# A change to a kernel

A Trainium2 kernel in raw Bass for eight cores. Each change is traced through the code before it is run; then its result is given, and at the end why.

## The inputs

The reference program's inputs, by name, type and shape, before any split over the cores:

~~~text
L0_attn_x: float32 [8, 4096, 1024]
L0_attn_W: float32 [1024, 1024]
L0_attn_b: float32 [1024]
L0_ffn_w1: float32 [4096, 1024]
L0_ffn_b1: float32 [4096]
L0_ffn_w2: float32 [1024, 4096]
L0_ffn_b2: float32 [1024]
L1_attn_Wk: float32 [1024, 1024]
L1_attn_Wv: float32 [1024, 1024]
L1_attn_Wo: float32 [1024, 1024]
L1_attn_freqs: float32 [1024]
L1_ffn_W_in: float32 [2040, 1024]
L1_ffn_b_in: float32 [2040]
L1_ffn_W_out: float32 [1024, 2040]
~~~

## The kernel

This version passes the check below. Parts that the changes do not touch are left out, as marked.

~~~python
import contextlib
import math
import numpy as np
import ml_dtypes
import concourse.bass as bass
import concourse.mybir as mybir
from concourse.bass_utils import run_bass_kernel_spmd
F32 = mybir.dt.float32
BF16 = mybir.dt.bfloat16
I32 = mybir.dt.int32
F8 = mybir.dt.float8e4
AF = mybir.ActivationFunctionType
ALU = mybir.AluOpType
AX = mybir.AxisListType
D = 1024
T = 4096
NKT = 8
NTT = 32
NCH = 8
TREE_DEPTH = 7
TREE_PAR = 8
N_NODES = 255
N_INNER = 127
NTILE = 2 * TREE_PAR
TWO_PI = 6.283185307179586
C1 = float(np.float32(6.28125))
C2 = float(np.float32(TWO_PI - 6.28125))
C3 = float(np.float32(TWO_PI - 6.28125 - float(np.float32(TWO_PI - 6.28125))))
INV2PI = float(np.float32(1.0 / TWO_PI))
HALF_PI = float(np.float32(math.pi / 2))
PI_F = float(np.float32(math.pi))
TWOPI_F = float(np.float32(TWO_PI))
# ... lines 33 to 35 left out
def _tree_slots():
    src = np.full(NTILE * 128, -1, dtype=np.int64)
# ... lines 38 to 43 left out
def _tree_paths():
    inner = np.zeros((128, 128), dtype=np.float32)
    leaf = np.zeros((128, 128), dtype=np.float32)
    need = np.zeros((128, 2), dtype=np.float32)
    for n in range(N_NODES):
        c, mat, col, which = n, inner, n, 0
        if n >= N_INNER:
            mat, col, which = leaf, n - N_INNER, 1
# ... lines 52 to 115 left out
        self.nc, self.es, self.block = nc, es, block
# ... lines 117 to 119 left out
def barrier(ctx):
    bl = ctx.block
    ctx.bars += 1
    n = ctx.bars
    def meet(me):
        def prog(eng):
            eng.nop().then_inc(ctx.bar[me], 1)
            for other in range(5):
                if other != me:
                    eng.wait_ge(ctx.bar[other], n)
        return prog
    bl.sync(meet(0))
    bl.tensor(meet(1))
    bl.vector(meet(2))
    bl.scalar(meet(3))
    bl.gpsimd(meet(4))
# ... lines 136 to 152 left out
def stage_attn(ctx, x_dram, xn_dram, e_dram, x1p_dram):
    nc, bl, es = ctx.nc, ctx.block, ctx.es
    base = (nc.sbuf_base + 31) // 32 * 32
    K = 1024
    def at(name, cols, dtype, off):
        return nc.alloc_sbuf_tensor_at("at_" + name, [128, cols], dtype, offset=base + off)
# ... lines 159 to 162 left out
    xn = at("xn", 2 * D, BF16, 160 * K)
# ... lines 164 to 172 left out
    ident = at("ident", 128, BF16, 198 * K + 2304)
# ... lines 174 to 189 left out
    def sem(name):
        return es.enter_context(nc.semaphore("at_" + name))
    es_ps = contextlib.ExitStack()
    pfe = [es_ps.enter_context(nc.psum_tensor("at_fe%d" % b, [128, 1024], F32)) for b in range(2)]
    ptx = [es_ps.enter_context(nc.psum_tensor("at_tx%d" % b, [128, 512], F32)) for b in range(2)]
    ptf = [es_ps.enter_context(nc.psum_tensor("at_tf%d" % b, [128, 512], F32)) for b in range(2)]
# ... lines 196 to 209 left out
    pe_mr, pe_t, pe_z, pe_c = sem("pe_mr"), sem("pe_t"), sem("pe_z"), sem("pe_c")
    act_sq, act_fe, act_tf = sem("act_sq"), sem("act_fe"), sem("act_tf")
    act_mr, act_x = sem("act_mr"), sem("act_x")
    dve_st, dve_ag, dve_rs, dve_n, dve_tx = sem("dve_st"), sem("dve_ag"), sem("dve_rs"), sem("dve_n"), sem("dve_tx")
    dve_mx, dve_cm, dve_ct, dve_nm, dve_dg = sem("dve_mx"), sem("dve_cm"), sem("dve_ct"), sem("dve_nm"), sem("dve_dg")
    dve_sub, dve_te, dve_z, dve_zr = sem("dve_sub"), sem("dve_te"), sem("dve_z"), sem("dve_zr")
    dve_inv, dve_o, dve_1 = sem("dve_inv"), sem("dve_o"), sem("dve_1")
    gp_0, gp_band, gp_b = sem("gp_0"), sem("gp_band"), sem("gp_b")
    N_C = 5
    n_half = 2 * _sb(7, 7) + 2
    def bands(a, b, r):
        lo = (4 * a + r) * 128 - 9 - 512 * b
        c0, c1 = max(lo, 0), min(lo + 146, 512)
# ... lines 223 to 314 left out
    def pe_prog(tensor):
        def turn_x(i):
# ... lines 317 to 319 left out
            dst = ptx[i % 2].bitcast(BF16)
# ... lines 321 to 324 left out
        def turn_f(i):
# ... lines 326 to 328 left out
            dst = ptf[i % 2].bitcast(BF16)
# ... lines 330 to 347 left out
        def turn_a(s, pos, h):
# ... lines 349 to 356 left out
            dst = ptx[u % 2].bitcast(BF16)
# ... lines 358 to 449 left out
    def act_prog(scalar):
# ... lines 451 to 474 left out
        def weigh(s, pos):
            g = 8 * s + pos
            t, turned = FILL[s][pos]
            if turned:
# ... lines 479 to 488 left out
                for r in range(4):
                    ins = scalar.activation(out=a16[:, (ri % 2) * 2048 + r * 512:(ri % 2) * 2048 + (r + 1) * 512],
                                            in_=ein[g % 3][:, r * 512:(r + 1) * 512], func=AF.Exp,
                                            bias=nm[:, 4 * s + r:4 * s + r + 1],
# ... lines 493 to 508 left out
        for q in range(NCH):
            for j in range(NKT):
                u = use_f(q, j)
                scalar.wait_ge(pe_f, 8 * q + j + 1)
                scalar.activation(out=fC[:, q * 4096 + j * 512:q * 4096 + (j + 1) * 512], in_=bank(u), func=AF.Identity,
                                  bias=bcol[:, j:j + 1]).then_inc(act_fe, 1)
# ... lines 515 to 533 left out
    def dve_prog(vector):
# ... lines 535 to 719 left out
        for s in range(NCH):
# ... lines 721 to 731 left out
            for _, kind, n in sorted(order):
                if kind == 1:
                    rows(4 * s + n)
                elif s + 1 < NCH:
                    item(s + 1, n)
                    after(s + 1, n - 1)
            if s + 1 < NCH:
                after(s + 1, 7)
# ... lines 740 to 749 stand in the diff
    sw2 = at("sw2", NTT * 1024, F8, 32 * K)
    wst = at("wst", 4 * 4096, BF16, 64 * K)
    xc = at("xc", 2 * NKT * 512, BF16, 128 * K)
    hC = at("hC", NTT * 512, BF16, 144 * K)
    xo = at("xo", 4 * D, F32, 176 * K)
    a2 = at("a2", D, F32, 192 * K)
    xnb = at("xnb", 2 * D, BF16, 196 * K)
    xs = at("xs", 2 * D, BF16, 200 * K)
    ident = at("ident", 128, BF16, 204 * K)
    ones = at("ones", 128, F32, 204 * K + 256)
# ... lines 760 to 766 left out
    def sem(name):
        return es.enter_context(nc.semaphore("ff_" + name))
    es_ps = contextlib.ExitStack()
    ph = [es_ps.enter_context(nc.psum_tensor("ff_ph%d" % b, [128, 512], F32)) for b in range(2)]
    pt = [es_ps.enter_context(nc.psum_tensor("ff_pt%d" % b, [128, 512], F32)) for b in range(2)]
    po = [es_ps.enter_context(nc.psum_tensor("ff_po%d" % b, [128, 1024], F32)) for b in range(2)]
# ... lines 773 to 777 left out
    st_x = [sem("st_x%d" % b) for b in range(4)]
    st_n = [sem("st_n%d" % b) for b in range(2)]
    pe_a, pe_h, pe_o, pe_t = sem("pe_a"), sem("pe_h"), sem("pe_o"), sem("pe_t")
    act_s, act_h = sem("act_s"), sem("act_h")
    dve_0, dve_1, dve_2, dve_a1, dve_a2 = sem("dve_0"), sem("dve_1"), sem("dve_2"), sem("dve_a1"), sem("dve_a2")
    dve_o, dve_x, dve_b, dve_g = sem("dve_o"), sem("dve_x"), sem("dve_b"), sem("dve_g")
    dve_p, dve_i, dve_n, dve_t, act_q = sem("dve_p"), sem("dve_i"), sem("dve_n"), sem("dve_t"), sem("act_q")
    xn_src = xn_dram.rearrange("p (k t) -> p k t", k=NKT)
    xn1_out = xn1_dram.rearrange("p (k t) -> p k t", k=NKT)
    def sync_prog(sync):
        d = ctx.t
        def load_xc(q):
            sync.dma_start(out=xc[:, (q % 2) * 4096:(q % 2 + 1) * 4096].rearrange("p (k t) -> p k t", k=NKT),
# ... lines 791 to 803 stand in the diff
                sync.dma_start(out=xn1_out[:, :, j * 128:(j + 1) * 128],
                               in_=xs[:, (j % 2) * D:(j % 2 + 1) * D].rearrange("p (k t) -> p k t", k=NKT)).then_inc(st_n[j % 2], 16)
                if j + 4 < NTT:
# ... lines 807 to 821 stand in the diff
        for c in range(16):
            if c >= 4:
                gpsimd.wait_ge(act_s, c - 3)
            w = wst[:, (c % 4) * 4096:(c % 4 + 1) * 4096]
            if c < 8:
                gpsimd.dma_start(out=w.rearrange("p (k n) -> p k n", k=NKT),
                                 in_=d["d_w1T"].rearrange("(k p) n -> p k n", p=128)[:, :, c * 512:(c + 1) * 512]).then_inc(ld_w1[c], 16)
# ... lines 829 to 834 stand in the diff
            tensor.wait_ge(dve_n, i + 1)
            if i >= 2:
                tensor.wait_ge(dve_t, i - 1)
            else:
                tensor.wait_ge(dve_a2, 1)
            dst = pt[i % 2].bitcast(BF16)
            for k in range(NKT):
                ins = tensor.transpose(dst[:, k * 128:(k + 1) * 128],
                                       xnb[:, (i % 2) * D + k * 128:(i % 2) * D + (k + 1) * 128], ident[:])
            ins.then_inc(pe_t, 1)
        tensor.wait_ge(dve_0, 1)
        tensor.wait_ge(ld_c, 32)
        for q in range(NCH):
# ... lines 848 to 867 left out
            for s in range(4):
                i = 4 * q + s
                if i >= 2:
                    tensor.wait_ge(dve_o, i - 1)
                for n in range(2):
                    for j in range(NTT):
                        if s == 0 and n == 0:
                            if q == 0 and j % 4 == 0:
                                tensor.wait_ge(act_s, 8 + j // 4 + 1)
                            if j == 0 or j >= NTT - 2:
                                tensor.wait_ge(act_h, NTT * q + max(j + 1, NTT - 2))
                        ins = tensor.matmul(po[i % 2][:, n * 512:(n + 1) * 512],
                                            hC[:, j * 512 + s * 128:j * 512 + (s + 1) * 128],
                                            sw2[:, j * 1024 + n * 512:j * 1024 + (n + 1) * 512],
                                            start=(j == 0), stop=(j == NTT - 1))
                    if s == 0 and n == 0 and q:
                        turn(i - 1)
                ins.then_inc(pe_o, 1)
                if i == 0:
                    tensor.wait_ge(dve_2, 8)
                    tensor.wait_ge(dve_a1, 8)
                    for n in range(2):
                        ins = tensor.matmul(pt[n][:], ones[:], sum2[:, n * 512:(n + 1) * 512], start=True, stop=True)
# ... lines 891 to 897 stand in the diff
            scalar.wait_ge(ld_w1[c], 16)
            scalar.wait_ge(dve_1, c + 1)
            scalar.activation(out=sw1[:].rearrange("p (k n) -> p k n", k=NKT)[:, :, c * 512:(c + 1) * 512],
                              in_=wst[:, (c % 4) * 4096:(c % 4 + 1) * 4096].rearrange("p (k n) -> p k n", k=NKT), func=AF.Sign, saturate=False).then_inc(act_s, 1)
        def gelu(q, j):
            r = NTT * q + j
            scalar.wait_ge(pe_h, r + 1)
            if q == 0 and j % 4 == 0:
                scalar.wait_ge(dve_a1, j // 4 + 1)
            if q and j == 0:
                scalar.wait_ge(pe_o, 4 * q)
            scalar.activation(out=hC[:, j * 512:(j + 1) * 512], in_=ph[r % 2][:], func=AF.Gelu,
                              scale=a1[:, j:j + 1], bias=b1[:, j:j + 1]).then_inc(act_h, 1)
        def root(i):
# ... lines 912 to 917 stand in the diff
        for c in range(8):
            if c + 1 < 8:
                sign1(c + 1)
            for j in range(4):
                gelu(0, 4 * c + j)
        for c in range(8):
            scalar.wait_ge(ld_w2[c], 16)
            scalar.wait_ge(dve_2, c + 1)
            scalar.activation(out=sw2[:, c * 4096:(c + 1) * 4096], in_=wst[:, (c % 4) * 4096:(c % 4 + 1) * 4096], func=AF.Sign, saturate=False).then_inc(act_s, 1)
        for q in range(NCH):
            if q:
# ... lines 929 to 934 stand in the diff
    bl.scalar(act_prog)
    def dve_prog(vector):
        def size1(c):
            vector.wait_ge(ld_w1[c], 16)
            if c >= 2:
                vector.wait_ge(pe_a, c - 1)
            vector.tensor_reduce(out=sum1[:, (c % 2) * 512:(c % 2 + 1) * 512],
                                 in_=wst[:, (c % 4) * 4096:(c % 4 + 1) * 4096].rearrange("p (k n) -> p n k", k=NKT),
                                 op=ALU.add, axis=AX.X, apply_absolute_value=True).then_inc(dve_1, 1)
        def alpha1(c):
            vector.wait_ge(pe_a, c + 1)
            vector.tensor_scalar(out=a1[:, 4 * c:4 * c + 4], in0=pt[0][:, 0:4], scalar1=1.0 / D, scalar2=None,
                                 op0=ALU.mult).then_inc(dve_a1, 1)
        def size2(c):
            vector.wait_ge(ld_w2[c], 16)
            w = wst[:, (c % 4) * 4096:(c % 4 + 1) * 4096].rearrange("p (j n) -> p n j", j=4)
            if c == 0:
                vector.tensor_reduce(out=sum2[:], in_=w, op=ALU.add, axis=AX.X, apply_absolute_value=True).then_inc(dve_2, 1)
            else:
                vector.wait_ge(dve_2, c)
                vector.tensor_reduce(out=a2[:], in_=w, op=ALU.add, axis=AX.X, apply_absolute_value=True).then_inc(dve_p, 1)
# ... lines 956 to 971 left out
        def keep(i):
            vector.wait_ge(pe_t, i + 1)
            if i >= 2:
                vector.wait_ge(st_n[i % 2], 16 * (i // 2))
            vector.tensor_copy(out=xs[:, (i % 2) * D:(i % 2 + 1) * D], in_=pt[i % 2].bitcast(BF16)[:]).then_inc(dve_t, 1)
        def normalize(i):
            x = xo[:, (i % 4) * D:(i % 4 + 1) * D]
            c = st[:, (i % 2) * 16:(i % 2 + 1) * 16]
            vector.wait_ge(act_q, i + 1)
            vector.reciprocal(out=c[:, 15:16], in_=c[:, 14:15]).then_inc(dve_i, 1)
            vector.wait_ge(dve_i, i + 1)
            if i >= 2:
# ... lines 984 to 994 stand in the diff
            if i and i % 4 == 0:
                keep(i - 1)
            elif i % 4 >= 2:
                keep(i - 2)
# ... lines 999 to 1001 left out
            vector.tensor_add(out=x, in0=po[i % 2][:], in1=x).then_inc(dve_o, 1)
            vector.wait_ge(dve_o, i + 1)
            vector.bn_stats(out=c[:, 0:6], in_=x[:, 0:512])
            vector.bn_stats(out=c[:, 6:12], in_=x[:, 512:1024]).then_inc(dve_x, 1)
            vector.wait_ge(dve_x, i + 1)
            vector.bn_aggr(out=c[:, 12:14], in_=c[:, 0:12]).then_inc(dve_b, 1)
            if i % 4 != 3 or i == NTT - 1:
# ... lines 1009 to 1075 stand in the diff
        sync.dma_start(
            out=xn[:, b * NKT * 512:(b + 1) * NKT * 512].rearrange("p (k t) -> p k t", k=NKT),
# ... lines 1078 to 1097 stand in the diff
                sync.wait_ge(dve_ev, i + 1)
                sync.dma_start(out=out_dram[i * 128:(i + 1) * 128, :], in_=xo[:, s * D:(s + 1) * D]).then_inc(st_out[s], 16)
            if q + 1 < NCH:
                for s in range(4):
                    i = 4 * (q + 1) + s
                    sync.wait_ge(st_out[s], 16 * (q + 1))
                    sync.dma_start(out=xo[:, s * D:(s + 1) * D], in_=x1_dram[i * 128:(i + 1) * 128, :]).then_inc(ld_x1[s], 16)
        for s in range(4):
# ... lines 1106 to 1123 stand in the diff
                n = 4 * q + h
                pe_, qe_ = ends[:, 0, :, 511], ends[:, 1, :, 511]
                cl, sl = rot[:, 2 * h:2 * h + 2], rot[:, 8 + 2 * h:8 + 2 * h + 2]
                gpsimd.wait_ge(dve_s, 4 * n + 4)
                if n == 0:
                    gpsimd.wait_ge(act_t, 9)
                if n:
                    gpsimd.wait_ge(gp_c, n)
                gpsimd.tensor_mul(out=cprod[:, 0:2], in0=pe_, in1=cl).then_inc(gp_x, 1)
                gpsimd.tensor_mul(out=cprod[:, 2:4], in0=qe_, in1=sl).then_inc(gp_x, 1)
                gpsimd.tensor_mul(out=cprod[:, 4:6], in0=qe_, in1=cl).then_inc(gp_x, 1)
                gpsimd.tensor_mul(out=cprod[:, 6:8], in0=pe_, in1=sl).then_inc(gp_x, 1)
                gpsimd.wait_ge(gp_x, 5 * n + 4)
                gpsimd.tensor_add(out=carry[:, 2 * h:2 * h + 2], in0=cprod[:, 0:2], in1=cprod[:, 2:4]).then_inc(gp_x, 1)
                gpsimd.tensor_sub(out=carry[:, 8 + 2 * h:8 + 2 * h + 2], in0=cprod[:, 4:6], in1=cprod[:, 6:8]).then_inc(gp_c, 1)
    bl.gpsimd(pool_prog)
    def pe_prog(tensor):
        def v_tiles(q):
            tensor.wait_ge(ld_xn[q % 2], 16 * (q // 2 + 1))
            if q == 0:
                tensor.wait_ge(ld_wv, 16)
            x0 = (q % 2) * NKT * 512
            for k in range(NKT):
                if k >= 4:
# ... lines 1148 to 1158 stand in the diff
            for p in range(TREE_PAR):
                for half in range(2):
                    j = 2 * p + half
                    if q == 0 and j % 4 == 0:
                        tensor.wait_ge(ld_win[j // 4], 16)
                    if j >= 4:
                        tensor.wait_ge(act_s, NTILE * q + j - 3)
                    else:
                        tensor.wait_ge(act_v, 8 * q + 4 + j + 1)
                    for c in range(NKT):
                        ins = tensor.matmul(ps[j % 4][:], win[:, c * 2048 + j * 128:c * 2048 + (j + 1) * 128],
                                            xn[:, x0 + c * 512:x0 + (c + 1) * 512], start=(c == 0), stop=(c == NKT - 1))
                    ins.then_inc(pe_l, 1)
                tensor.wait_ge(dve_dec, 8 * q + p + 1)
                for half in range(2):
                    if p:
# ... lines 1175 to 1180 stand in the diff
                v_tiles(q + 1)
# ... lines 1182 to 1187 stand in the diff
                if i >= 2:
                    tensor.wait_ge(dve_ev, i - 1)
                dst = po if s % 2 == 0 else pm
                for n in range(2):
                    for j in range(NTILE):
                        tensor.matmul(dst[:, n * 512:(n + 1) * 512],
                                      msk[:, j * 512 + s * 128:j * 512 + (s + 1) * 128],
                                      wout[:, j * 1024 + n * 512:j * 1024 + (n + 1) * 512], start=(j == 0), stop=False)
                    if s == 0 and n == 0:
                        tensor.wait_ge(dve_r, 4 * (q + 1))
                    r0 = (q % 2) * NKT * 512
                    for k in range(NKT):
                        ins = tensor.matmul(dst[:, n * 512:(n + 1) * 512],
                                            rr[:, r0 + k * 512 + s * 128:r0 + k * 512 + (s + 1) * 128],
                                            wo[:, k * 1024 + n * 512:k * 1024 + (n + 1) * 512], start=False, stop=(k == NKT - 1))
# ... lines 1203 to 1224 stand in the diff
                if q and k % 2 == 0:
                    scalar.wait_ge(dve_q, 4 * (q - 1) + k // 2 + 1)
                scalar.copy(out=vv[:, k * 512:(k + 1) * 512], in_=ps[k % 4][:]).then_inc(act_v, 1)
        v_evict(0)
        for q in range(NCH):
            for j in range(NTILE):
                if j % 2 == 0:
                    scalar.wait_ge(dve_dec, 8 * q + j // 2 + 1)
                else:
                    scalar.wait_ge(pe_l, NTILE * q + j + 1)
                if j >= 4:
# ... lines 1236 to 1312 stand in the diff
            vector.wait_ge(ld_x1[s], 16 * (i // 4 + 1))
            vector.tensor_add(out=xo[:, s * D:(s + 1) * D], in0=(po if s % 2 == 0 else pm)[:],
                              in1=xo[:, s * D:(s + 1) * D]).then_inc(dve_ev, 1)
        def masks(q, p):
            for half in range(2):
                j = 2 * p + half
                vector.wait_ge(pe_m, NTILE * q + j + 1)
                vector.wait_ge(act_s, NTILE * q + j + 1)
# ... lines 1321 to 1328 stand in the diff
                if p >= 2:
                    vector.wait_ge(pe_m, NTILE * q + 2 * (p - 2) + 2)
                elif q:
                    vector.wait_ge(pe_m, NTILE * (q - 1) + 2 * (6 + p) + 2)
                j = 2 * p
                vector.tensor_scalar(out=dec[:, (p % 2) * 512:(p % 2 + 1) * 512], in0=ps[j % 4][:],
# ... lines 1335 to 1341 stand in the diff
                if h:
                    evict(4 * q + h - 1)
            evict(4 * q + 3)
    bl.vector(dve_prog)
IN_NAMES = ["Wn", "w1T", "w2T", "WvT", "WoT", "WinT", "WoutT", "ident", "identf", "eps_col", "b_col", "b1_col", "fr_col",
            "band", "b2_row", "iota512_row", "paths", "need", "halfpi", "bin_col"]
# ... lines 1348 to 1354 left out
def build():
    nc = bass.Bass("TRN2", target_bir_lowering=False)
    es = contextlib.ExitStack()
    with es:
        dram = {}
        for nm in IN_NAMES:
            shape, dt = CONST_SPECS[nm]
            dram["d_" + nm] = nc.dram_tensor(nm, shape, dt, kind="ExternalInput").ap()
        dram["d_x"] = nc.dram_tensor("x", [T, D], F32, kind="ExternalInput").ap()
        for nm, (shape, dt) in HBM_T.items():
            dram["d_" + nm] = nc.dram_tensor(nm, shape, dt, kind="Internal").ap()
        dram["d_out"] = nc.dram_tensor("out", [T, D], F32, kind="ExternalOutput").ap()
        block = es.enter_context(nc.Block())
        ctx = Ctx(nc, es, block)
# ... lines 1369 to 1376 stand in the diff
def kernel(**inputs):
    common, per_core = host_prep(inputs)
    if not _BUILT:
        _BUILT.append(build())
# ... lines 1381 to 1383 left out
~~~

## The check

Each version is built for the chip and then run in the instruction-level simulator with its race detector on. The run must end, and the outputs must be finite and agree with the reference within bounds. A version can fail by a data race, a semaphore race, a deadlock, NaN or inf, wrong values, a read of memory that it has not written, or a refusal by the build. The simulator fills memory that was never written with NaN and refuses most reads of bytes that still belong to an earlier tile.

## Change 1, to the kernel above

~~~diff
--- before.py
+++ after.py
@@ -740,10 +740,56 @@
             rows(4 * s + 3)
     bl.vector(dve_prog)
     es_ps.close()
+def place_fg(ctx):
+    nc, es = ctx.nc, ctx.es
+    base = (nc.sbuf_base + 31) // 32 * 32
+    K = 1024
+    t = {}
+    def at(name, cols, dtype, off):
+        t[name] = nc.alloc_sbuf_tensor_at("fg_" + name, [128, cols], dtype, offset=base + off)
+    at("wout", NTILE * 1024, BF16, 0)
+    at("wo", NKT * 1024, BF16, 32 * K)
+    at("msk", NTILE * 512, BF16, 48 * K)
+    at("win", NKT * NTILE * 128, BF16, 64 * K)
+    at("wv", NKT * 1024, BF16, 96 * K)
+    at("cosu", NKT * 512, BF16, 112 * K)
+    at("sinu", NKT * 512, BF16, 120 * K)
+    at("xn", 2 * NKT * 512, BF16, 128 * K)
+    at("rr", 2 * NKT * 512, BF16, 144 * K)
+    at("vv", NKT * 512, BF16, 160 * K)
+    at("sums", 2 * 1024, F32, 168 * K)
+    at("xo", 4 * D, F32, 176 * K)
+    at("prod", 2 * 1024, BF16, 192 * K)
+    at("acts", 4 * 512, BF16, 196 * K)
+    at("dec", 2 * 512, BF16, 200 * K)
+    at("ang", 2048, F32, 64 * K)
+    at("turn", 2048, F32, 72 * K)
+    at("turni", 2048, I32, 80 * K)
+    at("iota", 512, F32, 88 * K)
+    off = 205 * K + 256
+    for name, cols, dtype, size in (("ones", 512, BF16, 2), ("paths", 256, BF16, 2), ("binc", NTILE, F32, 4),
+                                    ("carry", 16, F32, 4), ("rot", 16, F32, 4), ("need", 2, F32, 4), ("freq", NKT, F32, 4),
+                                    ("cprod", 8, F32, 4), ("halfpi", 1, F32, 4), ("small", 40, F32, 4),
+                                    ("smalli", 8, I32, 4)):
+        at(name, cols, dtype, off)
+        off += (cols * size + 31) // 32 * 32
+    assert base + off <= nc.sbuf_usable_end - 32
+    sems = {}
+    for name in ("ld_const", "ld_iota", "ld_wv", "ld_wo", "ld_wout", "ld_win0", "ld_win1", "ld_win2", "ld_win3", "ld_xn0", "ld_xn1",
+                 "act_t", "dve_t", "dve_chain"):
+        sems[name] = es.enter_context(nc.semaphore("fg_" + name))
+    ctx.fg, ctx.fg_sem = t, sems
 def stage_ffn(ctx, xn_dram, x1p_dram, x1_dram, xn1_dram):
     nc, bl, es = ctx.nc, ctx.block, ctx.es
     base = (nc.sbuf_base + 31) // 32 * 32
     K = 1024
+    fg, fg_sem = ctx.fg, ctx.fg_sem
+    fg_wv, fg_win, fg_wout, fg_wo, fg_xn = fg["wv"], fg["win"], fg["wout"], fg["wo"], fg["xn"]
+    cosu, sinu, ang, turn_, turni, iota = fg["cosu"], fg["sinu"], fg["ang"], fg["turn"], fg["turni"], fg["iota"]
+    freq, halfpi, rot, small, smalli, fg_ones = fg["freq"], fg["halfpi"], fg["rot"], fg["small"], fg["smalli"], fg["ones"]
+    fg_const, fg_iota, fg_t, fg_act, fg_chain = (fg_sem["ld_const"], fg_sem["ld_iota"], fg_sem["dve_t"], fg_sem["act_t"],
+                                                 fg_sem["dve_chain"])
+    fg_ldxn = [fg_sem["ld_xn0"], fg_sem["ld_xn1"]]
     def at(name, cols, dtype, off):
         return nc.alloc_sbuf_tensor_at("ff_" + name, [128, cols], dtype, offset=base + off)
     sw1 = at("sw1", NKT * T, F8, 0)
@@ -791,13 +837,18 @@
                            in_=xn_src[:, :, q * 512:(q + 1) * 512]).then_inc(ld_xc[q % 2], 16)
         def load_x(i):
             sync.dma_start(out=xo[:, (i % 4) * D:(i % 4 + 1) * D], in_=x1p_dram[i * 128:(i + 1) * 128, :]).then_inc(ld_x[i % 4], 16)
+        def load_xn1(q):
+            for b in range(2):
+                sync.wait_ge(st_n[b], 16 * 2 * (q + 1))
+            sync.dma_start(out=fg_xn[:, q * 4096:(q + 1) * 4096].rearrange("p (k t) -> p k t", k=NKT),
+                           in_=xn1_out[:, :, q * 512:(q + 1) * 512]).then_inc(fg_ldxn[q], 16)
         load_xc(0)
         sync.dma_start(out=ident[:], in_=d["d_ident"]).then_inc(ld_c, 16)
         sync.dma_start(out=b1[:], in_=d["d_b1_col"]).then_inc(ld_c, 16)
         load_xc(1)
         for i in range(4):
             load_x(i)
-        for i in range(NTT + 2):
+        for i in range(NTT + 1):
             if i >= 2:
                 j = i - 2
                 sync.wait_ge(dve_t, j + 1)
@@ -807,15 +858,25 @@
                     sync.wait_ge(st_x[j % 4], 16 * (j // 4 + 1))
                     load_x(j + 4)
             if i < NTT:
+                if i == 1:
+                    sync.dma_start(out=freq[:], in_=d["d_fr_col"]).then_inc(fg_const, 16)
+                    sync.dma_start(out=halfpi[:], in_=d["d_halfpi"]).then_inc(fg_const, 16)
+                    sync.dma_start(out=fg["binc"][:], in_=d["d_bin_col"]).then_inc(fg_const, 16)
+                    sync.dma_start(out=fg["paths"][:], in_=d["d_paths"]).then_inc(fg_const, 16)
+                    sync.dma_start(out=fg["need"][:], in_=d["d_need"]).then_inc(fg_const, 16)
+                    sync.wait_ge(act_s, 16)
+                    sync.dma_start(out=iota[:], in_=d["d_iota512_row"][0:1, :].partition_broadcast(128)).then_inc(fg_iota, 16)
                 if i % 4 == 0 and 1 <= i // 4 < NCH - 1:
                     sync.wait_ge(pe_h, NTT * (i // 4))
                     load_xc(i // 4 + 1)
+                if i == 4 * (NCH - 1):
+                    sync.wait_ge(pe_h, NTT * (NCH - 1))
+                    load_xn1(0)
                 sync.wait_ge(dve_x, i + 1)
                 sync.dma_start(out=x1_dram[i * 128:(i + 1) * 128, :], in_=xo[:, (i % 4) * D:(i % 4 + 1) * D]).then_inc(st_x[i % 4], 16)
-        for b in range(4):
-            sync.wait_ge(st_x[b], 16 * NCH)
-        for b in range(2):
-            sync.wait_ge(st_n[b], 16 * NTT // 2)
+                if i == 4 * (NCH - 1):
+                    sync.wait_ge(pe_h, NTT * NCH)
+                    load_xn1(1)
     bl.sync(sync_prog)
     def pool_prog(gpsimd):
         d = ctx.t
@@ -829,6 +890,20 @@
             else:
                 gpsimd.dma_start(out=w.rearrange("p (j n) -> p j n", j=4),
                                  in_=d["d_w2T"].rearrange("(j p) n -> p j n", p=128)[:, 4 * c - 32:4 * c - 28, :]).then_inc(ld_w2[c - 8], 16)
+        gpsimd.wait_ge(act_s, 16)
+        gpsimd.dma_start(out=fg_wv[:].rearrange("p (k n) -> p k n", k=NKT),
+                         in_=d["d_WvT"].rearrange("(k p) n -> p k n", p=128)).then_inc(fg_sem["ld_wv"], 16)
+        gpsimd.wait_ge(fg_act, 9)
+        for g in range(4):
+            gpsimd.dma_start(
+                out=fg_win[:].rearrange("p (k n) -> p k n", k=NKT)[:, :, g * 512:(g + 1) * 512],
+                in_=d["d_WinT"].rearrange("(k p) n -> p k n", p=128)[:, :, g * 512:(g + 1) * 512]).then_inc(fg_sem["ld_win%d" % g], 16)
+        gpsimd.wait_ge(pe_h, NTT * NCH)
+        gpsimd.dma_start(out=fg_wout[:].rearrange("p (k n) -> p k n", k=NTILE),
+                         in_=d["d_WoutT"].rearrange("(k p) n -> p k n", p=128)).then_inc(fg_sem["ld_wout"], 16)
+        gpsimd.wait_ge(pe_o, NTT)
+        gpsimd.dma_start(out=fg_wo[:].rearrange("p (k n) -> p k n", k=NKT),
+                         in_=d["d_WoT"].rearrange("(k p) n -> p k n", p=128)).then_inc(fg_sem["ld_wo"], 16)
     bl.gpsimd(pool_prog)
     def pe_prog(tensor):
         def turn(i):
@@ -891,7 +966,6 @@
                     ins.then_inc(pe_a, 1)
                 if s:
                     turn(i - 1)
-        turn(NTT - 1)
     bl.tensor(pe_prog)
     def act_prog(scalar):
         def sign1(c):
@@ -912,6 +986,21 @@
             c = st[:, (i % 2) * 16:(i % 2 + 1) * 16]
             scalar.wait_ge(dve_b, i + 1)
             scalar.activation(out=c[:, 14:15], in_=c[:, 13:14], func=AF.Sqrt, bias=epsc[:, 0:1]).then_inc(act_q, 1)
+        def table(h):
+            c = slice(h * 2048, (h + 1) * 2048)
+            scalar.wait_ge(fg_t, 1 + h)
+            scalar.activation(out=sinu[:, c], in_=ang[:], func=AF.Sin).then_inc(fg_act, 1)
+            scalar.wait_ge(fg_act, 3 * h + 1)
+            scalar.activation(out=ang[:], in_=ang[:], func=AF.Abs).then_inc(fg_act, 1)
+            scalar.wait_ge(fg_act, 3 * h + 2)
+            scalar.activation(out=cosu[:, c], in_=ang[:], func=AF.Sin, scale=-1.0, bias=halfpi[:, 0:1]).then_inc(fg_act, 1)
+        def table_ends():
+            scalar.wait_ge(fg_t, 3)
+            scalar.activation(out=rot[:, 8:16], in_=small[:, 0:8], func=AF.Sin).then_inc(fg_act, 1)
+            scalar.activation(out=small[:, 8:16], in_=small[:, 0:8], func=AF.Abs).then_inc(fg_act, 1)
+            scalar.wait_ge(fg_act, 8)
+            scalar.activation(out=rot[:, 0:8], in_=small[:, 8:16], func=AF.Sin, scale=-1.0,
+                              bias=halfpi[:, 0:1]).then_inc(fg_act, 1)
         scalar.wait_ge(ld_c, 32)
         scalar.wait_ge(dve_0, 2)
         sign1(0)
@@ -929,6 +1018,12 @@
                 for j in range(NTT):
                     gelu(q, j)
                 root(4 * q - 1)
+            if q == 1:
+                scalar.wait_ge(fg_const, 16 * 5)
+            if 1 <= q <= 2:
+                table(q - 1)
+            if q == 2:
+                table_ends()
             for s in range(3):
                 root(4 * q + s)
         root(NTT - 1)
@@ -984,11 +1079,53 @@
                 vector.wait_ge(pe_t, i - 1)
             vector.tensor_scalar(out=xnb[:, (i % 2) * D:(i % 2 + 1) * D], in0=x, scalar1=c[:, 12:13],
                                  scalar2=c[:, 15:16], op0=ALU.subtract, op1=ALU.mult).then_inc(dve_n, 1)
+        n_t = 0
+        def link(ins):
+            nonlocal n_t
+            n_t += 1
+            ins.then_inc(fg_chain, 1)
+        def angles(th, kf, ki):
+            link(vector.tensor_scalar(out=kf, in0=th, scalar1=INV2PI, scalar2=None, op0=ALU.mult))
+            vector.wait_ge(fg_chain, n_t)
+            link(vector.tensor_copy(out=ki, in_=kf))
+            vector.wait_ge(fg_chain, n_t)
+            link(vector.tensor_copy(out=kf, in_=ki))
+            for c in (C1, C2):
+                vector.wait_ge(fg_chain, n_t)
+                link(vector.scalar_tensor_tensor(out=th, in0=kf, scalar=-c, in1=th, op0=ALU.mult, op1=ALU.add))
+            for lim, op, step in ((PI_F, ALU.is_gt, -TWOPI_F), (-PI_F, ALU.is_lt, TWOPI_F)):
+                vector.wait_ge(fg_chain, n_t)
+                link(vector.tensor_scalar(out=kf, in0=th, scalar1=lim, scalar2=None, op0=op))
+                vector.wait_ge(fg_chain, n_t)
+                link(vector.scalar_tensor_tensor(out=th, in0=kf, scalar=step, in1=th, op0=ALU.mult, op1=ALU.add))
+            vector.wait_ge(fg_chain, n_t)
+            vector.tensor_scalar(out=th, in0=th, scalar1=-PI_F, scalar2=PI_F, op0=ALU.max, op1=ALU.min).then_inc(fg_t, 1)
+        def table(h):
+            if h == 0:
+                link(vector.memset(fg_ones[:], 1.0))
+                vector.wait_ge(fg_const, 16 * 5)
+                vector.wait_ge(fg_iota, 16)
+            else:
+                vector.wait_ge(fg_act, 3 * h)
+            for k in range(4):
+                link(vector.tensor_scalar(out=ang[:, k * 512:(k + 1) * 512], in0=iota[:],
+                                          scalar1=freq[:, 4 * h + k:4 * h + k + 1], scalar2=None, op0=ALU.mult))
+            vector.wait_ge(fg_chain, n_t)
+            angles(ang[:], turn_[:], turni[:])
+        def table_ends():
+            link(vector.tensor_scalar(out=small[:, 0:8], in0=freq[:], scalar1=512.0, scalar2=None, op0=ALU.mult))
+            vector.wait_ge(fg_chain, n_t)
+            angles(small[:, 0:8], small[:, 16:24], smalli[:])
         for i in range(NTT):
             x = xo[:, (i % 4) * D:(i % 4 + 1) * D]
             c = st[:, (i % 2) * 16:(i % 2 + 1) * 16]
             if i and i % 4 == 0:
                 normalize(i - 1)
+            if i == 4:
+                table(0)
+            elif i == 8:
+                table(1)
+                table_ends()
             vector.wait_ge(pe_o, i + 1)
             if i == 0:
                 vector.wait_ge(dve_a2, 1)
@@ -1009,67 +1146,38 @@
                 normalize(i)
             if i % 4 == 3:
                 keep(i - 1)
-        keep(NTT - 1)
     bl.vector(dve_prog)
     es_ps.close()
+    ctx.ff = dict(xnb=xnb, xs=xs, pt1=pt[1], ident=ident, st_n=st_n, st_x=st_x, pe_o=pe_o, pe_t=pe_t, dve_o=dve_o, dve_n=dve_n,
+                  dve_t=dve_t)
 def stage_fg(ctx, xn1_dram, x1_dram, out_dram):
-    nc, bl = ctx.nc, ctx.block
-    base = nc.sbuf_base
-    place = {}
-    def at(name, cols, dtype, nbytes):
-        off = place.get("_end", base)
-        off = (off + 31) // 32 * 32
-        place["_end"] = off + nbytes * cols
-        return nc.alloc_sbuf_tensor_at("fg_" + name, [128, cols], dtype, offset=off)
-    wv = at("wv", NKT * 1024, BF16, 2)
-    wo = at("wo", NKT * 1024, BF16, 2)
-    win = at("win", NKT * NTILE * 128, BF16, 2)
-    wout = at("wout", NTILE * 1024, BF16, 2)
-    xn = at("xn", 2 * NKT * 512, BF16, 2)
-    cosu = at("cosu", NKT * 512, BF16, 2)
-    sinu = at("sinu", NKT * 512, BF16, 2)
-    vv = at("vv", NKT * 512, BF16, 2)
-    prod = at("prod", 2 * 1024, BF16, 2)
-    sums = at("sums", 2 * 1024, F32, 4)
-    acts = at("acts", 4 * 512, BF16, 2)
-    dec = at("dec", 2 * 512, BF16, 2)
-    paths = at("paths", 256, BF16, 2)
-    need = at("need", 2, F32, 4)
-    binc = at("binc", NTILE, F32, 4)
-    freq = at("freq", NKT, F32, 4)
-    ones = at("ones", 512, BF16, 2)
-    carry = at("carry", 16, F32, 4)
-    rot = at("rot", 16, F32, 4)
-    cprod = at("cprod", 8, F32, 4)
-    halfpi = at("halfpi", 1, F32, 4)
-    small = at("small", 40, F32, 4)
-    smalli = at("smalli", 8, I32, 4)
-    scratch = (place["_end"] + 31) // 32 * 32
-    msk = at("msk", NTILE * 512, BF16, 2)
-    rr = at("rr", 2 * NKT * 512, BF16, 2)
-    xo = at("xo", 4 * D, F32, 4)
-    ang = nc.alloc_sbuf_tensor_at("fg_ang", [128, 4096], F32, offset=scratch)
-    turn = nc.alloc_sbuf_tensor_at("fg_turn", [128, 2048], F32, offset=scratch + 16384)
-    turni = nc.alloc_sbuf_tensor_at("fg_turni", [128, 2048], I32, offset=scratch + 24576)
-    iota = nc.alloc_sbuf_tensor_at("fg_iota", [128, 512], F32, offset=scratch + 32768)
-    assert place["_end"] <= nc.sbuf_usable_end - 32, place["_end"]
-    es = ctx.es
+    nc, bl, es = ctx.nc, ctx.block, ctx.es
+    fg, fg_sem, ff = ctx.fg, ctx.fg_sem, ctx.ff
+    wv, wo, win, wout, xn = fg["wv"], fg["wo"], fg["win"], fg["wout"], fg["xn"]
+    cosu, sinu, vv, prod, sums = fg["cosu"], fg["sinu"], fg["vv"], fg["prod"], fg["sums"]
+    acts, dec, paths, need, binc = fg["acts"], fg["dec"], fg["paths"], fg["need"], fg["binc"]
+    ones, carry, rot, cprod = fg["ones"], fg["carry"], fg["rot"], fg["cprod"]
+    msk, rr, xo = fg["msk"], fg["rr"], fg["xo"]
     def sem(name):
         return es.enter_context(nc.semaphore("fg_" + name))
-    ps = [es.enter_context(nc.psum_tensor("fg_ps%d" % b, [128, 512], F32)) for b in range(4)]
+    ps0 = es.enter_context(nc.psum_tensor("fg_ps0", [128, 512], F32))
+    ps1 = es.enter_context(nc.psum_tensor("fg_ps1", [128, 512], F32))
     pm = es.enter_context(nc.psum_tensor("fg_pm", [128, 1024], F32))
+    ps2 = es.enter_context(nc.psum_tensor("fg_ps2", [128, 512], F32))
+    ps3 = es.enter_context(nc.psum_tensor("fg_ps3", [128, 512], F32))
     po = es.enter_context(nc.psum_tensor("fg_po", [128, 1024], F32))
-    ld_const, ld_wv, ld_wo, ld_wout = sem("ld_const"), sem("ld_wv"), sem("ld_wo"), sem("ld_wout")
-    ld_win = [sem("ld_win%d" % g) for g in range(4)]
-    ld_xn = [sem("ld_xn%d" % b) for b in range(2)]
+    ps = [ps0, ps1, ps2, ps3]
+    ld_const, ld_wv, ld_wo, ld_wout = fg_sem["ld_const"], fg_sem["ld_wv"], fg_sem["ld_wo"], fg_sem["ld_wout"]
+    ld_win = [fg_sem["ld_win%d" % g] for g in range(4)]
+    ld_xn = [fg_sem["ld_xn%d" % b] for b in range(2)]
     ld_x1 = [sem("ld_x1%d" % b) for b in range(4)]
     st_out = [sem("st_out%d" % b) for b in range(4)]
     pe_l, pe_m, pe_v, pe_o = sem("pe_l"), sem("pe_m"), sem("pe_v"), sem("pe_o")
-    act_s, act_v, act_t = sem("act_s"), sem("act_v"), sem("act_t")
-    dve_t, dve_dec, dve_msk, dve_ev = sem("dve_t"), sem("dve_dec"), sem("dve_msk"), sem("dve_ev")
+    act_s, act_v, act_t = sem("act_s"), sem("act_v"), fg_sem["act_t"]
+    dve_dec, dve_msk, dve_ev = sem("dve_dec"), sem("dve_msk"), sem("dve_ev")
     dve_p, dve_q, dve_s, dve_m, dve_r = sem("dve_p"), sem("dve_q"), sem("dve_s"), sem("dve_m"), sem("dve_r")
     gp_c, gp_x, gp_0 = sem("gp_c"), sem("gp_x"), sem("gp_0")
-    N_CONST = 6
+    N_CONST = 5
     xn_src = xn1_dram.rearrange("p (k t) -> p k t", k=NKT)
     def load_xn(sync, q):
         b = q % 2
@@ -1078,20 +1186,18 @@
             in_=xn_src[:, :, q * 512:(q + 1) * 512]).then_inc(ld_xn[b], 16)
     def sync_prog(sync):
         d = ctx.t
-        sync.dma_start(out=freq[:], in_=d["d_fr_col"]).then_inc(ld_const, 16)
-        sync.dma_start(out=iota[:], in_=d["d_iota512_row"][0:1, :].partition_broadcast(128)).then_inc(ld_const, 16)
-        sync.dma_start(out=binc[:], in_=d["d_bin_col"]).then_inc(ld_const, 16)
-        sync.dma_start(out=paths[:], in_=d["d_paths"]).then_inc(ld_const, 16)
-        sync.dma_start(out=need[:], in_=d["d_need"]).then_inc(ld_const, 16)
-        sync.dma_start(out=halfpi[:], in_=d["d_halfpi"]).then_inc(ld_const, 16)
-        load_xn(sync, 0)
-        load_xn(sync, 1)
-        sync.wait_ge(act_t, 9)
         for i in range(4):
+            sync.wait_ge(ff["st_x"][i], 16 * NCH)
             sync.dma_start(out=xo[:, i * D:(i + 1) * D], in_=x1_dram[i * 128:(i + 1) * 128, :]).then_inc(ld_x1[i], 16)
+        last = NTT - 1
+        sync.wait_ge(ff["dve_t"], NTT)
+        sync.dma_start(out=xn1_dram.rearrange("p (k t) -> p k t", k=NKT)[:, :, last * 128:(last + 1) * 128],
+                       in_=ff["xs"][:, D:2 * D].rearrange("p (k t) -> p k t", k=NKT)).then_inc(ff["st_n"][1], 16)
         for q in range(NCH):
             if 1 <= q < NCH - 1:
                 sync.wait_ge(pe_l, NTILE * q)
+                for b in range(2):
+                    sync.wait_ge(ff["st_n"][b], 16 * 2 * (q + 2))
                 load_xn(sync, q + 1)
             for s in range(4):
                 i = 4 * q + s
@@ -1106,18 +1212,7 @@
             sync.wait_ge(st_out[s], 16 * NCH)
     bl.sync(sync_prog)
     def pool_prog(gpsimd):
-        d = ctx.t
         gpsimd.memset(carry[:], 0.0).then_inc(gp_0, 1)
-        gpsimd.dma_start(out=wv[:].rearrange("p (k n) -> p k n", k=NKT),
-                         in_=d["d_WvT"].rearrange("(k p) n -> p k n", p=128)).then_inc(ld_wv, 16)
-        for g in range(4):
-            gpsimd.dma_start(
-                out=win[:].rearrange("p (k n) -> p k n", k=NKT)[:, :, g * 512:(g + 1) * 512],
-                in_=d["d_WinT"].rearrange("(k p) n -> p k n", p=128)[:, :, g * 512:(g + 1) * 512]).then_inc(ld_win[g], 16)
-        gpsimd.dma_start(out=wout[:].rearrange("p (k n) -> p k n", k=NTILE),
-                         in_=d["d_WoutT"].rearrange("(k p) n -> p k n", p=128)).then_inc(ld_wout, 16)
-        gpsimd.dma_start(out=wo[:].rearrange("p (k n) -> p k n", k=NKT),
-                         in_=d["d_WoT"].rearrange("(k p) n -> p k n", p=128)).then_inc(ld_wo, 16)
         ends = sums[:].rearrange("p (s k t) -> p s k t", s=2, k=2)
         for q in range(NCH - 1):
             for h in range(4):
@@ -1148,11 +1243,19 @@
                     tensor.wait_ge(act_v, 8 * q + k - 3)
                 elif q:
                     tensor.wait_ge(act_s, NTILE * (q - 1) + 12 + k + 1)
+                elif k == 2:
+                    tensor.wait_ge(ff["dve_o"], NTT - 1)
                 for c in range(NKT):
                     ins = tensor.matmul(ps[k % 4][:], wv[:, c * 1024 + k * 128:c * 1024 + (k + 1) * 128],
                                         xn[:, x0 + c * 512:x0 + (c + 1) * 512], start=(c == 0), stop=(c == NKT - 1))
                 ins.then_inc(pe_v, 1)
         v_tiles(0)
+        tensor.wait_ge(ff["dve_n"], NTT)
+        tensor.wait_ge(ff["dve_t"], NTT - 2)
+        dst = ff["pt1"].bitcast(BF16)
+        for k in range(NKT):
+            ins = tensor.transpose(dst[:, k * 128:(k + 1) * 128], ff["xnb"][:, D + k * 128:D + (k + 1) * 128], ff["ident"][:])
+        ins.then_inc(ff["pe_t"], 1)
         tensor.wait_ge(ld_const, 16 * N_CONST)
         for q in range(NCH):
             x0 = (q % 2) * NKT * 512
@@ -1175,6 +1278,8 @@
                         tensor.wait_ge(dve_msk, NTILE * q + 2 * (p - 1) + half + 1)
                     elif q:
                         tensor.wait_ge(dve_ev, 4 * q)
+                    else:
+                        tensor.wait_ge(ff["dve_t"], NTT)
                     tensor.matmul(pm[:, half * 512:(half + 1) * 512], paths[:, half * 128:(half + 1) * 128],
                                   dec[:, (p % 2) * 512:(p % 2 + 1) * 512], start=True, stop=True).then_inc(pe_m, 1)
             if q + 1 < NCH:
@@ -1182,6 +1287,7 @@
             if q == 0:
                 tensor.wait_ge(ld_wout, 16)
                 tensor.wait_ge(ld_wo, 16)
+                tensor.wait_ge(ff["dve_o"], NTT)
             tensor.wait_ge(dve_msk, NTILE * (q + 1))
             for s in range(4):
                 i = 4 * q + s
@@ -1203,22 +1309,6 @@
                 ins.then_inc(pe_o, 1)
     bl.tensor(pe_prog)
     def act_prog(scalar):
-        for h in range(2):
-            a = ang[:, h * 2048:(h + 1) * 2048]
-            scalar.wait_ge(dve_t, 1 + h)
-            scalar.activation(out=sinu[:, h * 2048:(h + 1) * 2048], in_=a, func=AF.Sin).then_inc(act_t, 1)
-            scalar.wait_ge(act_t, 3 * h + 1)
-            scalar.activation(out=a, in_=a, func=AF.Abs).then_inc(act_t, 1)
-            scalar.wait_ge(act_t, 3 * h + 2)
-            if h == 0:
-                scalar.wait_ge(ld_const, 16 * N_CONST)
-            scalar.activation(out=cosu[:, h * 2048:(h + 1) * 2048], in_=a, func=AF.Sin, scale=-1.0,
-                              bias=halfpi[:, 0:1]).then_inc(act_t, 1)
-        scalar.wait_ge(dve_t, 3)
-        scalar.activation(out=rot[:, 8:16], in_=small[:, 0:8], func=AF.Sin).then_inc(act_t, 1)
-        scalar.activation(out=small[:, 8:16], in_=small[:, 0:8], func=AF.Abs).then_inc(act_t, 1)
-        scalar.wait_ge(act_t, 8)
-        scalar.activation(out=rot[:, 0:8], in_=small[:, 8:16], func=AF.Sin, scale=-1.0, bias=halfpi[:, 0:1]).then_inc(act_t, 1)
         def v_evict(q):
             for k in range(NKT):
                 scalar.wait_ge(pe_v, 8 * q + k + 1)
@@ -1236,77 +1326,54 @@
                     scalar.wait_ge(dve_msk, NTILE * q + j - 3)
                 elif q:
                     scalar.wait_ge(dve_msk, NTILE * (q - 1) + 12 + j + 1)
+                else:
+                    scalar.wait_ge(ff["pe_t"], NTT)
                 scalar.activation(out=acts[:, (j % 4) * 512:(j % 4 + 1) * 512], in_=ps[j % 4][:], func=AF.Silu,
                                   bias=binc[:, j:j + 1]).then_inc(act_s, 1)
             if q + 1 < NCH:
                 v_evict(q + 1)
     bl.scalar(act_prog)
     def dve_prog(vector):
-        n_t = 0
-        chain = sem("dve_chain")
-        def link(ins):
-            nonlocal n_t
-            n_t += 1
-            ins.then_inc(chain, 1)
-        def angles(th, kf, ki):
-            link(vector.tensor_scalar(out=kf, in0=th, scalar1=INV2PI, scalar2=None, op0=ALU.mult))
-            vector.wait_ge(chain, n_t)
-            link(vector.tensor_copy(out=ki, in_=kf))
-            vector.wait_ge(chain, n_t)
-            link(vector.tensor_copy(out=kf, in_=ki))
-            for c in (C1, C2):
-                vector.wait_ge(chain, n_t)
-                link(vector.scalar_tensor_tensor(out=th, in0=kf, scalar=-c, in1=th, op0=ALU.mult, op1=ALU.add))
-            for lim, op, step in ((PI_F, ALU.is_gt, -TWOPI_F), (-PI_F, ALU.is_lt, TWOPI_F)):
-                vector.wait_ge(chain, n_t)
-                link(vector.tensor_scalar(out=kf, in0=th, scalar1=lim, scalar2=None, op0=op))
-                vector.wait_ge(chain, n_t)
-                link(vector.scalar_tensor_tensor(out=th, in0=kf, scalar=step, in1=th, op0=ALU.mult, op1=ALU.add))
-            vector.wait_ge(chain, n_t)
-            vector.tensor_scalar(out=th, in0=th, scalar1=-PI_F, scalar2=PI_F, op0=ALU.max, op1=ALU.min).then_inc(dve_t, 1)
-        link(vector.memset(ones[:], 1.0))
-        vector.wait_ge(ld_const, 16 * N_CONST)
-        for h in range(2):
-            for k in range(4):
-                link(vector.tensor_scalar(out=ang[:, h * 2048 + k * 512:h * 2048 + (k + 1) * 512], in0=iota[:],
-                                          scalar1=freq[:, 4 * h + k:4 * h + k + 1], scalar2=None, op0=ALU.mult))
-            vector.wait_ge(chain, n_t)
-            angles(ang[:, h * 2048:(h + 1) * 2048], turn[:], turni[:])
-        link(vector.tensor_scalar(out=small[:, 0:8], in0=freq[:], scalar1=512.0, scalar2=None, op0=ALU.mult))
-        vector.wait_ge(chain, n_t)
-        angles(small[:, 0:8], small[:, 16:24], smalli[:])
-        vector.wait_ge(act_t, 9)
-        def rotor(q, h):
+        def rotor_turn(q, h):
+            n = 4 * q + h
+            c0 = h * 1024
+            vector.wait_ge(act_v, 8 * q + 2 * h + 2)
+            if n:
+                vector.wait_ge(dve_r, n)
+            vector.tensor_mul(out=prod[:, 0:1024], in0=vv[:, c0:c0 + 1024], in1=cosu[:, c0:c0 + 1024]).then_inc(dve_p, 1)
+            vector.tensor_mul(out=prod[:, 1024:2048], in0=vv[:, c0:c0 + 1024], in1=sinu[:, c0:c0 + 1024]).then_inc(dve_q, 1)
+        def rotor_sum(q, h, half):
+            n = 4 * q + h
+            if half == 0:
+                if n:
+                    vector.wait_ge(gp_c, min(n, 4 * (NCH - 1)))
+                else:
+                    vector.wait_ge(gp_0, 1)
+            src, dst = prod[:, half * 1024:(half + 1) * 1024], sums[:, half * 1024:(half + 1) * 1024]
+            vector.wait_ge(dve_p if half == 0 else dve_q, n + 1)
+            for k in range(2):
+                col = 8 * half + 2 * h + k
+                vector.tensor_tensor_scan(out=dst[:, k * 512:(k + 1) * 512], data0=ones[:],
+                                          data1=src[:, k * 512:(k + 1) * 512], initial=carry[:, col:col + 1],
+                                          op0=ALU.mult, op1=ALU.add).then_inc(dve_s, 1)
+        def rotor_back(q, h):
             n = 4 * q + h
             c0 = h * 1024
             pp, qq = prod[:, 0:1024], prod[:, 1024:2048]
-            ps_, qs_ = sums[:, 0:1024], sums[:, 1024:2048]
-            vector.wait_ge(act_v, 8 * q + 2 * h + 2)
-            if n:
-                vector.wait_ge(dve_r, n)
-            vector.tensor_mul(out=pp, in0=vv[:, c0:c0 + 1024], in1=cosu[:, c0:c0 + 1024]).then_inc(dve_p, 1)
-            vector.tensor_mul(out=qq, in0=vv[:, c0:c0 + 1024], in1=sinu[:, c0:c0 + 1024]).then_inc(dve_q, 1)
-            if n:
-                vector.wait_ge(gp_c, min(n, 4 * (NCH - 1)))
-            else:
-                vector.wait_ge(gp_0, 1)
-            for half in range(2):
-                src, dst = (pp, ps_) if half == 0 else (qq, qs_)
-                vector.wait_ge(dve_p if half == 0 else dve_q, n + 1)
-                for k in range(2):
-                    col = 8 * half + 2 * h + k
-                    vector.tensor_tensor_scan(out=dst[:, k * 512:(k + 1) * 512], data0=ones[:],
-                                              data1=src[:, k * 512:(k + 1) * 512], initial=carry[:, col:col + 1],
-                                              op0=ALU.mult, op1=ALU.add).then_inc(dve_s, 1)
             vector.wait_ge(dve_s, 4 * n + 2)
-            vector.tensor_mul(out=pp, in0=ps_, in1=cosu[:, c0:c0 + 1024]).then_inc(dve_m, 1)
+            vector.tensor_mul(out=pp, in0=sums[:, 0:1024], in1=cosu[:, c0:c0 + 1024]).then_inc(dve_m, 1)
             vector.wait_ge(dve_s, 4 * n + 4)
-            vector.tensor_mul(out=qq, in0=qs_, in1=sinu[:, c0:c0 + 1024]).then_inc(dve_m, 1)
+            vector.tensor_mul(out=qq, in0=sums[:, 1024:2048], in1=sinu[:, c0:c0 + 1024]).then_inc(dve_m, 1)
             r0 = (q % 2) * NKT * 512
             vector.wait_ge(dve_m, 2 * n + 2)
             if q >= 2:
                 vector.wait_ge(pe_o, 4 * (q - 1))
             vector.tensor_add(out=rr[:, r0 + c0:r0 + c0 + 1024], in0=pp, in1=qq).then_inc(dve_r, 1)
+        def rotor(q, h):
+            rotor_turn(q, h)
+            rotor_sum(q, h, 0)
+            rotor_sum(q, h, 1)
+            rotor_back(q, h)
         def evict(i):
             s = i % 4
             vector.wait_ge(pe_o, i + 1)
@@ -1321,8 +1388,12 @@
                 vector.scalar_tensor_tensor(out=msk[:, j * 512:(j + 1) * 512], in0=pm[:, half * 512:(half + 1) * 512],
                                             scalar=need[:, half:half + 1], in1=acts[:, (j % 4) * 512:(j % 4 + 1) * 512],
                                             op0=ALU.is_equal, op1=ALU.mult).then_inc(dve_msk, 1)
-        for h in range(4):
-            rotor(0, h)
+        vector.wait_ge(act_t, 9)
+        rotor(0, 0)
+        vector.wait_ge(ff["pe_t"], NTT)
+        vector.wait_ge(ff["st_n"][1], 16 * (NTT // 2 - 1))
+        vector.tensor_copy(out=ff["xs"][:, D:2 * D], in_=ff["pt1"].bitcast(BF16)[:]).then_inc(ff["dve_t"], 1)
+        vector.wait_ge(ff["st_n"][0], 16 * NTT // 2)
         for q in range(NCH):
             for p in range(TREE_PAR):
                 vector.wait_ge(pe_l, NTILE * q + 2 * p + 1)
@@ -1335,7 +1406,19 @@
                                      scalar1=binc[:, j:j + 1], scalar2=0.0, op0=ALU.add, op1=ALU.is_gt).then_inc(dve_dec, 1)
                 if p:
                     masks(q, p - 1)
+                if q == 0:
+                    if p == 1:
+                        rotor_turn(0, 1)
+                    elif p == 3:
+                        rotor_sum(0, 1, 0)
+                    elif p == 5:
+                        rotor_sum(0, 1, 1)
+                    elif p == 7:
+                        rotor_back(0, 1)
             masks(q, TREE_PAR - 1)
+            if q == 0:
+                rotor(0, 2)
+                rotor(0, 3)
             for h in range(4):
                 if q + 1 < NCH:
                     rotor(q + 1, h)
@@ -1369,8 +1452,8 @@
         ctx.t.update(dram)
         stage_attn(ctx, ctx.t["d_x"], ctx.t["d_xnC_h"], ctx.t["d_e_h"], ctx.t["d_x1p_h"])
         barrier(ctx)
+        place_fg(ctx)
         stage_ffn(ctx, ctx.t["d_xnC_h"], ctx.t["d_x1p_h"], ctx.t["d_x1_h"], ctx.t["d_xn1C_h"])
-        barrier(ctx)
         stage_fg(ctx, ctx.t["d_xn1C_h"], ctx.t["d_x1_h"], ctx.t["d_out"])
     return nc
 _BUILT = []
~~~

### Trace

1. Hunks in order.
 - `place_fg` lays out the last stage's SBUF at fixed offsets and makes 14 shared semaphores.
 - `stage_ffn` sync: constants, iota, `load_xn1(0/1)`; the tail waits on `st_x` and `st_n` go, and the loop stops at `NTT + 1`.
 - Pool: loads of wv, win, wout, wo. PE and DVE: last `turn` and `keep` removed. ACT and DVE: sine tables in q = 1, 2 and i = 4, 8.
 - `stage_fg`: PSUM order ps0, ps1, pm, ps2, ps3, po; last transpose, copy and store move here; rotor split up.
 - `build`: second barrier removed.

2. SBUF map, FFN against fg, in KiB. FFN: sw1 0–32, sw2 32–64, wst 64–96 (4·4096·2 B = 32 KiB), free 96–128, xc 128–144, hC 144–176, xo 176–192, a2 192–196, xnb 196–200, xs 200–204, ident 204–204.25, ones 204.25–204.75, the rest in unseen lines. fg: wout 0–32 over sw1, wo 32–48 and msk 48–64 over sw2, win/ang/turn/turni/iota 64–96 over wst, wv 96–112, cosu/sinu 112–128, xn 128–144 over xc, rr 144–160, vv 160–168, sums 168–176 over hC, xo over xo, prod over a2, acts over xnb, dec 200–202 over xs, smalls from 205.25.

3. Do the smalls fit? Bytes: ones 1024, paths 512, binc 64, carry 64, rot 64, need 32, freq 32, cprod 32, halfpi 32, small 160, smalli 32: total 2048. They end at 207.25 KiB. The 16 KiB reserve leaves about 208 KiB, and the assert asks for 32 bytes more. The sum holds unless the base takes more than about 700 bytes beyond that reserve. FFN's small tensors between 204.75 and 205.25 (512 bytes: b1 128, a1 128, st 128, epsc 8) are in left-out lines; 392 bytes plus rounding fits there, and sum1 and sum2 lie elsewhere, unseen.

4. Are the wst bytes free when iota (88–90) and ang are written? Sync waits `act_s, 16`: all sixteen Sign reads. DVE's size reads: sign c waits `dve_1` or `dve_2` c+1, so those reads are done too. ang by DVE at i = 4 follows `fg_iota`, hence act_s 16. Closed. For c = 8..15 `dve_2` counts only the accumulated adds, each after its own reduce.

5. Sync order for a cycle: at i = 1, sync waits act_s 16 before it issues the x1 store 1. At i = 0 sync waits dve_x 1, so pe_o 1, which already needs all w2 Signs. No cycle.

6. DVE `table(0)` at i = 4 waits fg_const 80 and fg_iota, both issued at sync i = 1 before dve_x 2. ACT `table(0)` at q = 1 after `root(3)`, waits fg_t 1. `root(3)` needs dve_b 4; DVE does `normalize(3)` at i = 4 first, which needs act_q 4, then table(0). Then DVE needs pe_o 5, PE needs gelu(1,·), which ACT ran before root(3). At i = 8 DVE table(1) waits fg_act 3: ACT issues table(0) at q = 1, before root(4); done. ACT q = 2 table(1) waits fg_t 2, then `table_ends` fg_t 3. Counts: table h increments 3, so 3h+1, 3h+2; ends 7, 8, 9. `wait fg_act 8` is after Abs of small; ok. ang for h = 1 is rewritten after fg_act 3, which is cosu's read; fine. turn and turni are DVE only, chained.

7. Does DVE `angles` order its last op against the next? The last clamp increments fg_t, not chain; `table_ends` touches small, smalli and freq, while turn's last read is by a step waited on. Within table, writes of four ang slices are waited by n_t. The ones memset is linked, covered by n_t. Closed. halfpi is read by ACT after fg_const 80.

8. Pool: wv to 96–112, free in FFN. win waits fg_act 9: table writers and readers of 64–96 done? iota's last read and turni precede fg_t 2 and 3; ang's last read is fg_act 6. Closed. wout over sw1 waits pe_h 256, all first-layer matmuls. wo over sw2 waits pe_o 32, all second-layer matmuls. msk over sw2 is written after dve_dec, pe_m; `masks` in q = 0 needs explicit order with the second-layer reads: PE's fg matmuls come later, in order, and pe_m follows. Matmuls complete in program order on PE, as the Trainium skill's TensorE page states. DVE itself also waited pe_o 32 in the loop.

9. Sync `load_xn1(0)` at i = 28: waits pe_h 224, so xc slot 0 for q = 6 (0..4095) is read. Half b = 0 waits st_n[0] ≥ 32 and st_n[1] ≥ 32: four tiles 0..3 stored. At i = 28 stores up to j = 26 issued; fine. xc chunk 7 sits in slot 1, loaded at i = 24. `load_xn1(1)` at the end of i = 28 waits pe_h 256, before x1 stores 29+; PE reaches pe_h 256 before pe_o 29, provided gelu(7,·) runs; ACT's gelu(7) needs pe_o 28. Is anything needing sync's later steps? DVE i = 28 is done; normalize and keep need st_n for earlier tiles: keep(27) at i = 28 waits st_n[1] ≥ 16·13 = tile 25, stored at i = 27. Fine. PE q = 7 before its first-layer end needs `turn(27)` only inside s = 0.

10. Is the st_n wait legal when several increments could fly? Waiting st_n[b] ≥ 32 with stores 2..13 already on the same semaphore. A store on st_n[b] for j is issued after dve_t j+1, and keep(j) waited st_n for j−2, so at most one per semaphore flies. Closed. The same holds in fg: `st_n[b] ≥ 32(q+2)` for q = 6 asks 256 = 16 stores. st_n[1] gets 16 counting the moved store 31; st_n[0] has tile 30. Sync's FFN loop now has i up to 32, so j ≤ 30. Good.

11. Sync fg head: waits st_x[i] ≥ 128, then loads xo slot i with x1 rows 0..3. st_x[3] is tile 31. Does DVE still read xo slot 3 in `normalize(31)`? In the FFN the last xo reader is normalize(31) on DVE: it reads `x = xo[:, 3*D:4*D]` and increments dve_n 32. Sync's wait is only st_x[3] ≥ 128, which follows the store, gated by dve_x 32. normalize(31) comes after `bn_aggr`, root(31) on ACT, reciprocal, then the read of x. What orders the load into fg xo slot 3 with that read?

12. In the FFN the refill `load_x(j + 4)` came after `sync.wait_ge(dve_t, j + 1)` as well as st_x, thus after normalize(j). In fg the four loads precede `sync.wait_ge(ff["dve_t"], NTT)`. For slot 2, tile 30: sync at i = 32 waited dve_t 31, after keep(30), so dve_n 31. Slots 0 and 1 likewise. For slot 3 only st_x[3] = 128 stands, a DMA completing about 2 µs after dve_x 32. The load then writes 188–192 KiB while normalize(31) may be reading.

13. Could dve_t 31 order it by chance? Sync's i = 32 waits dve_t 31: `keep(30)`. Where does DVE run it? At i = 31: `elif i % 4 >= 2: keep(i - 2)` gives keep(29) early; after bn_aggr, `if i % 4 != 3 or i == NTT - 1: normalize(i)` runs normalize(31); then `if i % 4 == 3: keep(i - 1)` is keep(30). So dve_t 31 is incremented by an instruction following normalize(31) on DVE, and sync waits on it before the fg loads. keep(30) also waits pe_t 31.

14. Is DVE queue order enough for completion? The VectorE page says the next op does not start until the pipe empties unless unheld, and that program order does not make written data visible; for reads, the normalize's reads precede keep(30)'s, in a strict FIFO engine. A later compute instruction completing implies an earlier one on that engine has read its inputs. Also keep(30) sits behind `wait_ge(pe_t, 31)`: turn(30) on PE is issued in s = 3 after pe_o 32 and needs dve_n 31 only. So the link is DVE in-order completion; the same kind of link serves FFN's old refills, where keep(j) came through pe_t and dve_n j+1. This suspicion narrows to DVE order, and the queue is strict FIFO, so the read precedes.

15. PSUM. FFN: ph0, ph1 = banks 0, 1; pt0, pt1 = 2, 3; po0 = 4–5, po1 = 6–7. fg: ps0, ps1 = 0, 1; pm = 2–3; ps2, ps3 = 4, 5; po = 6–7. v_tiles(0) k = 0, 1 write banks 0, 1: last gelu reads were waited by act_h during the second-layer matmuls. k = 2, 3 need po0 free: last tile i = 30, `dve_o ≥ 31`. k ≥ 4 waits act_v. The transpose into pt1 = bank 3 waits dve_n 32 and dve_t 30 (keep(29) read pt1). pt0 keep(30): pm half 0 waits dve_t 32. po in fg waits dve_o 32. Closed.

16. acts 196–200 over xnb: ACT waits pe_t 32 for q = 0, j < 4. dec 200–202 over xs slot 0: DVE waits st_n[0] ≥ 256. prod over a2 192–196: a2 is DVE's own buffer, and DVE has waited dve_o 32 since its last read. vv over hC 160–168: act_v follows pe_v, after all second-layer matmuls. sums: DVE after act_v. carry is fresh; rr over hC likewise.

17. Deadlock at the join: PE waits dve_n 32 after v_tiles(0), and v_evict frees ps for k ≥ 4; DVE `wait act_t 9`, rotor(0,0) needs act_v 2 and gp_0, then pe_t 32. Pool's memset comes after the wo DMA, whose wait is pe_o 32. ACT's v_evict(0) needs pe_v only. Sync waits dve_t 32 before store 31. No cycle. q = 0 rotor waits: rotor_sum(0,1,0) at p = 3 needs gp_c 1; Pool needs dve_s 4 and gp_x.

18. Rotor_turn(0,1) waits dve_r 1, given by rotor(0,0). v_tiles(1) on PE waits ld_xn[1] ≥ 16 and act_s, fine; v_evict(1) waits `dve_q, 4*(q-1) + k//2 + 1`, so k = 4 needs dve_q 3 from rotor(0,2), after masks(0,7), which need pe_m 16 and act_s 16, both earlier. Closed. The PE out matmuls wait dve_r 4, met after rotor(0,3).

19. Load of xn chunk 2 waits pe_l 16: v_tiles(0) precede on PE. xo out loop waits dve_ev. ld_xn1: load_xn1(1) was FFN's; count 16·(q//2+1) holds.

20. Weighing: the riskiest access is the xo slot-3 load against normalize(31), closed by `keep(i - 1)` after it with sync's `wait_ge(dve_t, j + 1)`. Next are the FFN smalls in unseen lines. No printed line gives a failure, so a pass is expected, with some risk from the tight tail at 207.25 KiB.

Verdict before the run: it passes the check (chance of passing: 77 in 100).

### Result

The version passed the check. It also gave the right result on a Trainium2 chip.

## Why change 1 passed

A near version failed with a data race:

~~~text
RaceCondition: Single-core race (core 0)
WRITE(xn1C_h) without proper synchronization with prior op WRITE(xn1C_h) that updates ff_st_n1 to 256, but this WRITE only waited on ff_st_n1 >= 240. Both are SDMA packets (numbered per (queue, engine) ring, over the whole run, in the order their producers registered them): prior is packets on HWDGE queue of SP (qSPDynamicHW) engines 0,1,2,3,4,5,6,7,8,9,10,11,12,13,14,15 (#222 on engine 0); current is packets on HWDGE queue of SP (qSPDynamicHW) engines 0,1,2,3,4,5,6,7,8,9,10,11,12,13,14,15 (#227 on engine 0): same ring (engine 0), but no packet from #222 up to (not including) #227 carries DMB  [cut]
[cut]
~~~

From that version to this one:

~~~diff
--- before.py
+++ after.py
@@ -849,5 +849,5 @@
         for i in range(4):
             load_x(i)
-        for i in range(NTT + 2):
+        for i in range(NTT + 1):
             if i >= 2:
                 j = i - 2
~~~

The near version broke where the store of tile 31 had moved into the last stage. FFN's loop now reads `for i in range(NTT + 1):`. The last trip is i = 32, so j = i - 2 = 30 and the loop stores tiles 0 to 30. Tile 31 is stored once, after `sync.wait_ge(ff["dve_t"], NTT)`, and brings `st_n[1]` to 16·16 = 256.

The near version differs only in `range(NTT + 2)`. Its trip i = 33 stores tile 31 too, once `dve_t` is 32, and the moved store writes the same columns of `xn1C_h` again. That fits the message: the prior WRITE takes `ff_st_n1` to 256, while the current one waited only for 240. The 240 is the copy's `vector.wait_ge(ff["st_n"][1], 16 * (NTT // 2 - 1))`, reached through `dve_t`.

The deciding rule is in the Trainium skill's DMA page and the message agrees: two DMAs on one queue and engine that write the same bytes are not ordered; a wait for the first one's full semaphore count orders them. Both stores read `xs` slot 1, which no printed line rewrites between them, so the bytes are likely equal; what the near version does on a chip is not run.

The trace in hindsight. The forecast was right. Step 10 decided it: "i up to 32, so j ≤ 30", with the moved store as the 16th on `st_n[1]`. It did not state the double store that a longer loop would cause.

Step 4 is false in "`dve_2` counts only the accumulated adds": for `c == 0` the `tensor_reduce` into `sum2` increments it itself.
Step 12 is false in "For slot 3 only st_x[3] = 128 stands": FFN trip i = 32 already waited for `dve_t` 31, as step 13 found.
Step 9 is false in "normalize and keep need st_n": `normalize` waits for `pe_t` there, and only `keep` waits for `st_n`.
Step 14 is false in "needs dve_n 31 only", since `turn(30)` also waits for `dve_t` 29, and in "the same kind of link": the old refills were ordered by the semaphores `dve_n`, `pe_t` and `dve_t`, not by DVE's queue order alone.

Steps 2, 3 and 8 rested on left-out lines: where `sum1`, `sum2` and the small tensors lie, and that 96–128 KiB is free. The pass settles the space sum and shows no overlap that the checker reports.

To carry over. When a tail iteration's DMA store moves to a later stage, recount the old loop's last index so that the tile is stored once, and check that any second store to those bytes waits for the first one's full semaphore count.
